# A change to a kernel

A Trainium2 kernel in raw Bass. Each change is traced through the code before it is run; then its result is given, and at the end why.

## The inputs

From the reference program:

~~~python
kernel_name = 'mk_seq_postln_d1_jaxref_r8_f053d9'
~~~

The reference program's inputs, by name, type and shape:

~~~text
L0_attn_q: float32 [4, 512, 128]
L0_attn_Wq: float32 [128, 128]
L0_attn_Wk: float32 [128, 128]
L0_attn_Wv: float32 [128, 128]
L0_attn_Wo: float32 [128, 128]
L0_attn_bo: float32 [128]
L0_ffn_Wqkv: float32 [6, 128, 3072]
L0_ffn_q_scale: float32 [6, 64]
L0_ffn_k_scale: float32 [6, 64]
L0_ffn_Wo: float32 [6, 1024, 128]
L0_ffn_ln_g: float32 [6, 128]
L0_ffn_ln_b: float32 [6, 128]
L0_ffn_W1: float32 [6, 128, 682]
L0_ffn_b1: float32 [6, 682]
L0_ffn_W2: float32 [6, 341, 128]
L0_ffn_b2: float32 [6, 128]
~~~

## The kernel

This version passes the check below. Parts that the changes do not touch are left out, as marked.

~~~python
from contextlib import ExitStack
import numpy as np
import concourse.bass as bass
from concourse import mybir
F32 = mybir.dt.float32
BF16 = mybir.dt.bfloat16
F16 = mybir.dt.float16
U16 = mybir.dt.uint16
ALU = mybir.AluOpType
ACT = mybir.ActivationFunctionType
AX = mybir.AxisListType
P = 128
B, L, C = 4, 512, 128
TPB = L // P
TPL = B * TPB
LN_EPS = 1e-5
XW = L + 8
AH, AD = 16, 8
AROWS = 64 + 36
SLOPE_PARTS = [1 if (h + 1) * 8 % AH == 0 else 2 for h in range(AH)]
STEPS = 4 * 3
DEPTH = 6
TILES = DEPTH * TPL
HEADS, DH = 16, 64
INNER = HEADS * DH
PAIRS = HEADS // 2
WIN = 32
WPT = P // WIN
FF = int(C * 4 * 2 / 3)
FCH = -(-FF // P)
BIAS = 2 * FF + FCH * P
FFN_COLS = BIAS + 2 * FCH + 3
STAGED = 3
GH = 4
GROUPS = HEADS // GH
UNITS = DEPTH * B
QUARTERS = UNITS * GROUPS
LAG_FF = 7
STEPS_ALL = QUARTERS + 9
def alibi_attention(nc, args, state, first_weights):
    x, eye, wqkvT, woT, bo, q_const, k_const, relu_const, slope_const = args
    x_shift, x1_tok, ident, identb, halfneg, eps = state
    with ExitStack() as ctx:
        def sb(name, shape, dt=F32):
            return ctx.enter_context(nc.sbuf_tensor(name, shape, dt))
        def sem(name):
            return ctx.enter_context(nc.semaphore(name))
# ... lines 48 to 76 left out
        max_bank = [ctx.enter_context(nc.psum_tensor(f"a_max{i}", [P, L], F32)) for i in range(2)]
        sT_bank = ctx.enter_context(nc.psum_tensor("a_sT", [P, 4, L], F32))
        o_bank = ctx.enter_context(nc.psum_tensor("a_o", [P, L], F32))
        misc = ctx.enter_context(nc.psum_tensor("a_misc", [P, TPB, P], F32))
# ... lines 81 to 83 left out
        turnq_mm, turnk_mm, qT_ok, kT_ok, p1_mm, max_ok, m_ok, m_mm, mT_ok, mrow_ok = map(
            sem, ["a_turnq_mm", "a_turnk_mm", "a_qT_ok", "a_kT_ok", "a_p1_mm", "a_max_ok", "a_m_ok", "a_m_mm",
                  "a_mT_ok", "a_mrow_ok"])
        sT_mm, exp_ok, o_mm, oT_ok, back_mm, rden_ok, o_ok, oc_mm, oc_ok, y_mm = map(
            sem, ["a_sT_mm", "a_exp_ok", "a_o_mm", "a_oT_ok", "a_back_mm", "a_rden_ok", "a_o_ok", "a_oc_mm", "a_oc_ok",
                  "a_y_mm"])
# ... lines 90 to 92 left out
        def upto(eng, s, b, per_batch, count):
            n = b * per_batch + count
            if isinstance(n, int) and n <= 0:
                return
            eng.wait_ge(s, n)
        def run(batch, eng, tail):
            batch(0, False, True)
            with eng.Fori(1, B - 1) as b:
                batch(b, True, True)
            batch(B - 1, True, False)
            if tail is not None:
                tail(B - 1)
        def rows(b):
            return x1_tok[:, bass.ds(b * TPB, TPB), :]
# ... lines 107 to 120 left out
            def batch(b, behind, ahead):
                for g in range(4):
                    upto(sp, mT_ok, b, 4, g + 1)
                    for piece in range(3):
                        sp.dma_start(qT[48 + piece:49 + piece, 4 * g:4 * g + 4, :], mT[4 * piece:4 * piece + 4, :]
                                     ).then_inc(mrow_ok, 16)
# ... lines 127 to 129 left out
        def _(pe):
            def first_pass(b, g, units):
                for unit in units:
                    i, h, u = unit // 4, 4 * g + unit % 4, 16 * g + unit
                    upto(pe, max_ok, b, 64, u - 1)
                    out = max_bank[u % 2]
                    pe.matmul(out[:], qT[:, h, i * P:(i + 1) * P], kT[:, h, :], start=True, stop=True)
                    for piece in range(SLOPE_PARTS[h]):
                        last = pe.matmul(out[:, i * P:(i + 1) * P], relu_sb[:, 0, :], slope_sb[:, h, piece, :],
                                         start=False, stop=True, skip_group_check=True)
                    last.then_inc(p1_mm, 1)
# ... lines 141 to 155 left out
            def scores(b, g, j, half):
                if j == 0 and half == 0:
                    pe.wait_ge(mrow_ok, (b * 4 + g + 1) * 48)
                u = 8 * g + 2 * j + half
                upto(pe, exp_ok, b, 32, u - 1)
                for n in range(2):
                    h = 4 * g + 2 * half + n
# ... lines 163 to 168 left out
            def weigh(b, g, j):
                upto(pe, exp_ok, b, 32, 8 * g + 2 * j + 2)
                if j == 0:
                    upto(pe, oT_ok, b, 4, g)
                for n in range(4):
                    last = pe.matmul(o_bank[32 * n:32 * n + 32, :], v_ext[:, j, 4 * g + n, :],
                                     prob[:, j % 2, n, :], start=(j == 0), stop=(j == TPB - 1),
                                     skip_group_check=True)
                last.then_inc(o_mm, 1)
            def turn_back(b, g):
                upto(pe, oT_ok, b, 4, g + 1)
                upto(pe, mT_ok, b, 4, g + 2 if g < 3 else 4)
                if g == 3:
                    upto(pe, o_ok, b, 4, 3)
                for t in range(TPB):
                    last = pe.matmul(misc[:, t, :], oT[:, t * P:(t + 1) * P], ident[:], start=True, stop=True,
                                     is_transpose=True)
                last.then_inc(back_mm, 1)
# ... lines 187 to 212 left out
            def turn_outputs(b):
                upto(pe, o_ok, b, 4, 4)
                for t in range(TPB):
                    last = pe.matmul(misc[:, t, :], o_tok[:, t].rearrange("p h d -> p (h d)"), ident[:],
                                     start=True, stop=True, is_transpose=True)
                last.then_inc(oc_mm, 1)
            def project_out(b):
                upto(pe, oc_ok, b, 1, 1)
                for t in range(TPB):
                    last = pe.matmul(misc[:, t, :], ocT[:, t, :], wo_sb[:], start=True, stop=True)
                last.then_inc(y_mm, 1)
            def turn_x1(b):
                upto(pe, x1_ok, b, 1, 1)
                upto(pe, sum_ok, b, 1, 1)
                for t in range(TPB):
                    last = pe.matmul(misc[:, t, :], x1[:, t, :], ident[:], start=True, stop=True, is_transpose=True)
                last.then_inc(x1T_mm, 1)
            def tail(b):
                turn_back(b, 3)
                turn_outputs(b)
                project_out(b)
                turn_x1(b)
# ... lines 235 to 285 left out
        def _(act):
            def copy(out, in_):
                return act.activation(out, in_, ACT.Copy)
            def turned_x(b):
                act.wait_ge(xT_mm, b + 1)
                if b > 1:
                    act.wait_ge(qkv_mm, b - 1)
                copy(xT[:, b % 2], misc[:]).then_inc(xT_ok, 1)
            def projections(b):
                act.wait_ge(qkv_mm, b + 1)
                copy(qkv[:, b * TPB:b * TPB + 2, :], sT_bank[:, 0:2, 0:3 * C]).then_inc(qkv_ok, 1)
            def tail(b):
                upto(act, oc_mm, b, 1, 1)
                upto(act, y_mm, b, 1, 0)
                copy(ocT[:], misc[:]).then_inc(oc_ok, 1)
            def batch(b, behind, ahead):
                if behind:
                    tail(b - 1)
                upto(act, o_mm, b, 16, 0)
                copy(v_ext[:, :, :, 0:AD], qkv[:, bass.ds(b * TPB, TPB), 2 * C:3 * C].rearrange(
                    "p t (h d) -> p t h d", d=AD)).then_inc(v_ok, 1)
                upto(act, m_mm, b, 4, 1)
                copy(mT[:], turned_maxima).then_inc(mT_ok, 1)
                for g in range(4):
                    for j in range(TPB):
                        for half in range(2):
# ... lines 312 to 314 left out
                            act.activation(prob[:, j % 2, 2 * half:2 * half + 2, :],
                                           sT_bank[:, 2 * half:2 * half + 2, :], ACT.Exp).then_inc(exp_ok, 1)
                    if g < 3:
                        upto(act, m_mm, b, 4, g + 2)
                        copy(mT[:], turned_maxima).then_inc(mT_ok, 1)
                    upto(act, o_mm, b, 16, 4 * g + 4)
                    upto(act, back_mm, b, 4, g)
                    copy(oT[:], o_bank[:]).then_inc(oT_ok, 1)
            turned_maxima = misc[0:12, 0:2, :].bitcast(BF16).rearrange("p a n -> p (a n)")
            act.wait_ge(loaded, 16 * 9)
# ... lines 325 to 340 left out
            def times(out, in_, n):
                ones = factor[:, n:n + 1].unsqueeze(2).unsqueeze(3).broadcast_to([P, TPB, AH, AD])
                return pool.tensor_tensor(out, in_, ones, ALU.mult)
            def split(b, part, tok, slots):
                def heads(ap):
                    return ap.rearrange("p t (h d) -> p t h d", d=AD)
                def place(n):
                    return tok[:, :, :, n * AD:(n + 1) * AD]
# ... lines 349 to 363 left out
            def tail(b):
                upto(pool, mv_ok, b, 1, 1)
                upto(pool, x1_ok, b, 1, 0)
                pool.tensor_tensor(rstd[:], mv[:, :, 1], eps[:, 0:TPB], ALU.add).then_inc(eps_ok, 1)
                upto(pool, eps_ok, b, 1, 1)
                pool.tensor_tensor(rstd[:], rstd[:], halfneg[:, 0:TPB], ALU.pow).then_inc(rstd_ok, 1)
            def batch(b, behind, ahead):
                upto(pool, qkv_ok, b, 0 if behind else 2, 2 * B if behind else 2)
                upto(pool, turnk_mm, b, 4, 0)
                split(b, 0, q_tok, ((0, 1, 4), (2, 3), (5,)))
                split(b, 1, k_tok, ((0, 2, 5), (1, 3), (4,)))
                if behind:
                    tail(b - 1)
# ... lines 377 to 379 left out
        def _(dve):
            def maxima(b, g, units):
                for unit in units:
                    u = 16 * g + unit
                    upto(dve, p1_mm, b, 64, u + 1)
                    if unit == 0:
                        upto(dve, m_ok, b, 4, g)
                    dve.tensor_reduce(negmax[:, unit // 4, unit % 4:unit % 4 + 1], max_bank[u % 2][:], AX.X, ALU.max,
                                      negate=True).then_inc(max_ok, 1)
            def split_maxima(b, g):
                upto(dve, max_ok, b, 64, 16 * g + 16)
                upto(dve, m_mm, b, 4, g)
                n = 3 * g
                dve.tensor_copy(m_tok[:, :, 0, :], negmax[:]).then_inc(step_ok, 1)
                upto(dve, step_ok, b, STEPS, n + 1)
                dve.tensor_tensor(m_rest[:], negmax[:], m_tok[:, :, 0, :], ALU.subtract).then_inc(step_ok, 1)
                upto(dve, step_ok, b, STEPS, n + 2)
                dve.tensor_copy(m_tok[:, :, 1, :], m_rest[:]).then_inc(step_ok, 1)
                upto(dve, step_ok, b, STEPS, n + 3)
                dve.tensor_tensor(m_tok[:, :, 2, :], m_rest[:], m_tok[:, :, 1, :], ALU.subtract).then_inc(m_ok, 1)
            def divide(b, g):
                upto(dve, back_mm, b, 4, g + 1)
                upto(dve, o_ok, b, 4, g)
                src = misc[:].rearrange("p t (h n) -> p t h n", n=32)
                dve.reciprocal(rden[:], src[:, :, :, AD]).then_inc(rden_ok, 1)
                upto(dve, rden_ok, b, 4, g + 1)
                if g == 0:
                    upto(dve, oc_mm, b, 1, 0)
                dve.tensor_tensor(o_tok[:, :, 4 * g:4 * g + 4, :], src[:, :, :, 0:AD],
                                  rden[:].unsqueeze(3).broadcast_to([P, TPB, 4, AD]), ALU.mult).then_inc(o_ok, 1)
            def projections(b):
                dve.wait_ge(qkv_mm, b + 1)
                dve.tensor_copy(qkv[:, b * TPB + 2:(b + 1) * TPB, :], sT_bank[:, 2:4, 0:3 * C]).then_inc(qkv_ok, 1)
            def turned(b, n):
                for turned_to, bank, mm, ok in ((qT, max_bank[0], turnq_mm, qT_ok), (kT, max_bank[1], turnk_mm, kT_ok)):
                    upto(dve, mm, b, 4, n + 1)
                    for a in range(2):
                        src = bank[64 * a:64 * a + 64, :].bitcast(BF16).rearrange("p (k l) -> p k l", k=2)
                        last = dve.tensor_copy(turned_to[0:64, 4 * n + a:4 * n + a + 3:2, :], src)
                    last.then_inc(ok, 1)
            def statistics(b):
                upto(dve, y_mm, b, 1, 1)
                dve.tensor_tensor(total[:], misc[:], rows(b), ALU.add).then_inc(sum_ok, 1)
                upto(dve, sum_ok, b, 1, 1)
# ... lines 424 to 435 left out
            def normalize(b):
                upto(dve, rstd_ok, b, 1, 1)
                upto(dve, x1T_mm, b, 1, 0)
                for t in range(TPB):
                    last = dve.tensor_scalar(x1[:, t, :], total[:, t, :], mv[:, t, 0:1], rstd[:, t:t + 1],
                                             ALU.subtract, ALU.mult)
                last.then_inc(x1_ok, 1)
                upto(dve, x1_ok, b, 1, 1)
                dve.tensor_scalar(rows(b), x1[:], 1.0, None, ALU.mult)
            def shifted(b):
                upto(dve, x1T_mm, b, 1, 1)
                flat = misc[:].rearrange("p t n -> p (t n)")
                dve.tensor_copy(x_shift[0:64, bass.ds(b * XW, L)], flat[0:64])
                dve.tensor_copy(x_shift[64:P, bass.ds(b * XW + 1, L)], flat[64:P]).then_inc(xw_ok, 1)
            def tail(b):
                divide(b, 3)
                statistics(b)
                normalize(b)
                shifted(b)
# ... lines 455 to 494 left out
def value_half(wv_in, k, wqkv, layer, a):
    to = wv_in[:, k].rearrange("p (q a d) -> p a q d", a=2, d=DH)[:, a]
    at = 2 * INNER + a * (INNER // 2)
    return to, wqkv[layer][:, at:at + INNER // 2].rearrange("p (q d) -> p q d", d=DH)
def fold_values(nc, wqkv, wo, wv_in, wo_in, loaded, wvo, ident):
    with ExitStack() as ctx:
        wvT = ctx.enter_context(nc.sbuf_tensor("wvT", [P, 2, PAIRS, P], F32))
        turned = ctx.enter_context(nc.psum_tensor("v_turned", [P, PAIRS, P], F32))
        folded = [ctx.enter_context(nc.psum_tensor(f"v_folded{a}", [P, PAIRS, P], F32)) for a in range(2)]
        turn_mm, wvT_ok, fold_mm, even_ok, odd_ok = (
            ctx.enter_context(nc.semaphore(n)) for n in ("v_turn_mm", "wvT_ok", "fold_mm", "wvo_even_ok", "wvo_odd_ok"))
        block = ctx.enter_context(nc.Block())
        @block.sync
        def _(sp):
            for l in range(STAGED, DEPTH):
                k = l % STAGED
                sp.wait_ge(fold_mm, l - STAGED + 1)
                for a in range(2):
                    sp.dma_start(*value_half(wv_in, k, wqkv, l, a)).then_inc(loaded[k], 16)
                sp.dma_start(wo_in[:, k], wo[l]).then_inc(loaded[k], 16)
        @block.tensor
        def _(pe):
            def turn(l):
                pe.wait_ge(loaded[l % STAGED], 48 * (l // STAGED + 1))
                if l:
                    pe.wait_ge(wvT_ok, l)
                for p in range(PAIRS):
                    last = pe.matmul(turned[:, p, :], wv_in[:, l % STAGED, p * P:(p + 1) * P], ident[:], start=True, stop=True, is_transpose=True)
                last.then_inc(turn_mm, 1)
# ... lines 524 to 537 left out
        def _(act):
            for l in range(DEPTH):
                act.wait_ge(turn_mm, l + 1)
                if l > 1:
                    act.wait_ge(fold_mm, l - 1)
                act.activation(wvT[:, l % 2], turned[:], ACT.Copy).then_inc(wvT_ok, 1)
                if l:
                    act.wait_ge(fold_mm, l)
                    act.activation(wvo[:, l - 1, 0:HEADS:2, :], folded[0][:], ACT.Copy).then_inc(even_ok, 1)
            act.wait_ge(fold_mm, DEPTH)
            act.activation(wvo[:, DEPTH - 1, 0:HEADS:2, :], folded[0][:], ACT.Copy).then_inc(even_ok, 1)
        @block.vector
        def _(dve):
            for l in range(DEPTH):
                dve.wait_ge(fold_mm, l + 1)
                dve.tensor_copy(wvo[:, l, 1:HEADS:2, :], folded[1][:]).then_inc(odd_ok, 1)
def projection_block(wqk, wqkv, layer, part, half):
    to = wqk[:, layer % 2, part, half, :].rearrange("p (h d) -> p h d", d=DH // 2)
    columns = wqkv[layer][:, part * INNER:(part + 1) * INNER].rearrange("p (h g d) -> p g h d", g=2, d=DH // 2)
    return to, columns[:, half]
def local_layers(nc, args, state, held):
# ... lines 559 to 561 left out
    with ExitStack() as ctx:
        def sb(name, shape, dt=F32):
            return ctx.enter_context(nc.sbuf_tensor(name, shape, dt))
        def ps(name, shape):
            return ctx.enter_context(nc.psum_tensor(name, shape, F32))
        def sem(name):
            return ctx.enter_context(nc.semaphore(name))
# ... lines 569 to 575 left out
        same_head = sb("same_head", [P, P])
        pick_head = sb("pick_head", [P, GH])
        sq = sb("sq", [P, 2, L])
        sumk = sb("sumk", [P, L])
        sumq = sb("sumq", [P, L])
        rk = sb("rk", [P, L])
        rq = sb("rq", [P, 2, TPB * GH])
        rq8 = sb("rq8", [P, 2, TPB * GH])
        pk = sb("pk", [P, 4, L])
        pq = sb("pq", [P, 4, L])
# ... lines 586 to 588 left out
        kpad = sb("kpad", [P, 2, 2, WIN + L])
        s_in = sb("s_in", [P, 2, TPB * GH, 2 * WIN])
        s_max = sb("s_max", [P, TPB * GH])
        lower = sb("lower", [P, 2, TPB * GH])
        prob = sb("prob", [P, 2, TPB * GH, 2 * WIN])
        den = sb("den", [P, TPB * GH])
        rden = sb("rden", [P, TPB * GH])
        pT = sb("pT", [P, 2, 2, TPB * GH, WIN])
        zT = sb("zT", [P, 2, WPT, TPB, GH, WIN])
        xk_own = sb("xk_own", [P, 2, TPB, P])
        xk_prev = sb("xk_prev", [P, 2, TPB, P])
# ... lines 600 to 604 left out
        hid = sb("hid", [P, FCH, L])
        bank_a = ps("bank_a", [P, 2, L])
        bank_z = ps("bank_z", [P, WPT, L])
        bank_y = ps("bank_y", [P, L])
        bank_f = ps("bank_f", [P, L])
        const_in, const_ok, prev_zero, kpad_zero = map(sem, ["const_in", "const_ok", "prev_zero", "kpad_zero"])
        k_mm, q_mm, sumk_mm, sumq_mm, s_mm, z_mm, y_mm = map(
            sem, ["k_mm", "q_mm", "sumk_mm", "sumq_mm", "s_mm", "z_mm", "y_mm"])
        xk_mm, xt_mm, xnT_mm, gate_mm, lin_mm, ff_mm = map(
            sem, ["xk_mm", "xt_mm", "xnT_mm", "gate_mm", "lin_mm", "ff_mm"])
        sqk_ok, sqq_ok, lnk_ok, rk_ok, lnq_ok, rq_ok, exp_ok, z01_ok, z23_ok, xk_ok, xnT_ok, gelu_ok = map(
            sem, ["sqk_ok", "sqq_ok", "lnk_ok", "rk_ok", "lnq_ok", "rq_ok", "exp_ok", "z01_ok", "z23_ok", "xk_ok",
                  "xnT_ok", "gelu_ok"])
        sqk0_ok, sqq0_ok, pk2_ok, pq2_ok = map(sem, ["sqk0_ok", "sqq0_ok", "pk2_ok", "pq2_ok"])
        pk_ok, pq_ok, floor_ok, den_ok, rden_ok, pT_ok, mask_ok, max_ok, rq8_ok, lower_ok = map(
            sem, ["pk_ok", "pq_ok", "floor_ok", "den_ok", "rden_ok", "pT_ok", "mask_ok", "max_ok", "rq8_ok", "lower_ok"])
        xa_ok, xf_ok, bn_ok, mv_ok, xn_ok, hid_ok = map(sem, ["xa_ok", "xf_ok", "bn_ok", "mv_ok", "xn_ok", "hid_ok"])
        sumk_ok, sumq_ok, rotk_ok, kfin_ok, qfin_ok, pn_ok, eps_ok, rstd_ok = map(
            sem, ["sumk_ok", "sumq_ok", "rotk_ok", "kfin_ok", "qfin_ok", "pn_ok", "eps_ok", "rstd_ok"])
        kpad_in, qpair_in, prev_in = sem("kpad_in"), sem("qpair_in"), sem("prev_in")
        def after(eng, s, n, each=1):
            if n >= 0:
                eng.wait_ge(s, (n + 1) * each)
        def quarter(n):
            return 0 <= n < QUARTERS
        def unit_at(s, stage):
            u, left = divmod(s - LAG_FF - stage, GROUPS)
            return u if left == 0 and 0 <= u < UNITS else None
        def rows_at(s):
            u, left = divmod(s - 1, GROUPS)
            return u if left == 0 and 0 <= u < UNITS else None
        def layer_of(u):
            return u // B
        def cols(u, lo=0, hi=P, shift=0):
            at = (u % B) * XW + shift
            return x_shift[lo:hi, at:at + L]
        def tile_cols(u, t):
            at = (u % B) * XW + t * P
            return x_shift[:, at:at + P]
        block = ctx.enter_context(nc.Block())
        @block.sync
        def _(sp):
            for hh in range(GH):
                for part in range(2):
                    for half in range(2):
                        at = 2 * part * DH + half * (DH // 2)
                        sp.dma_start(scale_sb[32 * hh:32 * hh + 32, 2 * part + half, :],
                                     qk_scales.rearrange("a (l n) -> (a n) l", l=DEPTH)[at:at + DH // 2], allow_slow_non_contiguous=True
                                     ).then_inc(const_in, 16)
            sp.dma_start(rot_sb[:], rot_base).then_inc(const_in, 16)
            sp.dma_start(mask_sb[:], masks).then_inc(const_in, 16)
            def load_projection(layer):
                for part in range(2):
                    for half in range(2):
                        sp.dma_start(*projection_block(wqk_sb, wqkv, layer, part, half)).then_inc(qk_loaded, 16)
            def step(s):
                n = s
                if quarter(n):
                    after(sp, qfin_ok, n)
                    after(sp, s_mm, n - 1)
                    for p in range(2):
                        for half in range(2):
                            sp.dma_start(qpair[64 * half:64 * half + 64, p, :],
                                         qfin[64 * p:64 * p + 64, half, :]).then_inc(qpair_in, 16)
                    after(sp, kfin_ok, n)
                    for hh in range(GH):
                        p, e = hh // 2, hh % 2
                        for half in range(2):
                            to = 64 * half + 32 * e
                            sp.dma_start(kpad[to:to + 32, p, e, WIN:WIN + L],
                                         kfin[32 * hh:32 * hh + 32, half, :]).then_inc(kpad_in, 16)
                u = rows_at(s)
                if u is not None:
                    after(sp, xk_ok, u)
                    after(sp, z_mm, 4 * (u - 2) + 3)
                    sp.dma_start(xk_prev[WIN:P, u % 2], xk_own[0:P - WIN, u % 2]).then_inc(prev_in, 16)
                    sp.dma_start(xk_prev[0:WIN, u % 2, 1:TPB], xk_own[P - WIN:P, u % 2, 0:TPB - 1]).then_inc(prev_in, 16)
                layer, left = divmod(s, 16)
                if left == 2 and layer + 1 < DEPTH:
                    after(sp, q_mm, 16 * layer - 1)
                    load_projection(layer + 1)
                layer, left = divmod(s - 4 * B - LAG_FF - 2, 16)
                if left == 0 and 0 <= layer < DEPTH - 1:
                    after(sp, xf_ok, B * layer + B - 1)
                    sp.dma_start(ffn_sb[:], ffn[layer + 1]).then_inc(ffn_loaded, 16)
            sp.wait_ge(prev_zero, 1)
            sp.wait_ge(kpad_zero, 1)
            for s in range(STEPS_ALL):
                step(s)
        @block.tensor
        def _(pe):
            def project(n, part, mm):
                u, g = divmod(n, GROUPS)
                for half in range(2):
                    last = pe.matmul(bank_a[:, half, :],
                                     wqk_sb[:, layer_of(u) % 2, part, half, g * P:(g + 1) * P], cols(u),
                                     start=True, stop=True)
                last.then_inc(mm, 1)
            def weigh_rows(n):
                u = n // GROUPS
                for t in range(TPB):
                    for c, rows in enumerate((xk_prev, xk_own)):
                        for w in range(WPT):
                            at = slice(WIN * w, WIN * w + WIN)
                            last = pe.matmul(bank_z[:, w, t * P:(t + 1) * P], rows[at, u % 2, t, :],
                                             pT[at, n % 2, c, t * GH:(t + 1) * GH, :].rearrange("p h q -> p (h q)"),
                                             start=(c == 0), stop=(c == 1), skip_group_check=True)
                last.then_inc(z_mm, 1)
            def project_out(n):
                u, g = divmod(n, GROUPS)
                for hh in range(GH):
                    last = pe.matmul(bank_y[:].rearrange("p (t w q) -> p t w q", w=WPT, q=WIN),
                                     wvo[:, layer_of(u), GH * g + hh, :],
                                     zT[:, n % 2, :, :, hh, :].rearrange("p w t q -> p t w q"),
                                     start=(g == 0 and hh == 0), stop=(g == GROUPS - 1 and hh == GH - 1),
                                     skip_group_check=True)
                last.then_inc(y_mm, 1)
            def scores(n):
                for t in range(TPB):
                    for p in range(2):
                        for w in range(WPT):
                            at = t * P + w * WIN
                            c = (t % 2) * 2 * P + p * P
                            last = pe.matmul(bank_z[WIN * w:WIN * w + WIN, t // 2, c:c + P],
                                             qpair[:, p, at:at + WIN],
                                             kpad[:, p, :, at:at + 2 * WIN], start=True, stop=True,
                                             skip_group_check=True)
                last.then_inc(s_mm, 1)
            def first_half(out, u, half, j):
                n = min(P, FF - j * P)
                return pe.matmul(out[0:n, :], w1_sb[:, half * FF + j * P:half * FF + j * P + n], xnT[:],
                                 start=True, stop=True)
            def turn(out, tiles, mm):
                for t in range(TPB):
                    last = pe.matmul(out[:, t * P:(t + 1) * P], tiles(t), ident[:], start=True, stop=True,
                                     is_transpose=True)
                last.then_inc(mm, 1)
            def step(s):
                n, c, e, h = s, s - 1, s - 3, s - 4
                u_sum, u_back, u_gate, u_lin, u_out = (unit_at(s, k) for k in (1, 2, 3, 4, 5))
                u_rows = rows_at(s)
                if quarter(n):
                    after(pe, qk_loaded, layer_of(n // GROUPS), 64)
                    after(pe, sqq_ok, n - 1)
                    after(pe, pq_ok, n - 1)
                    after(pe, xf_ok, n // GROUPS - B)
                    project(n, 1, k_mm)
                if quarter(h):
                    after(pe, z01_ok, h)
                    after(pe, z23_ok, h)
                    if h % GROUPS == 0:
                        after(pe, xa_ok, h // GROUPS - 1)
                    project_out(h)
                if quarter(n):
                    after(pe, sqk_ok, n)
                    after(pe, pk_ok, n)
                    project(n, 0, q_mm)
                for stage, back, ok in ((2, 0, xn_ok), (2, 1, xnT_ok), (3, 1, gelu_ok), (4, 1, hid_ok), (5, 1, xf_ok)):
                    v = unit_at(s - back, stage)
                    if v is not None:
                        after(pe, ok, v)
                if rows_at(s - 1) is not None:
                    after(pe, xk_ok, rows_at(s - 1))
                if quarter(e):
                    after(pe, pT_ok, e)
                    after(pe, mask_ok, min(c - 1, QUARTERS - 1))
                    after(pe, xk_ok, e // GROUPS)
                    after(pe, prev_in, e // GROUPS, 32)
                    weigh_rows(e)
                if quarter(n):
                    after(pe, sumk_ok, n)
                    after(pe, lnq_ok, n - 1)
                    pe.matmul(bank_f[:], same_head[:], sumk[:], start=True, stop=True).then_inc(sumk_mm, 1)
                if quarter(c):
                    after(pe, kpad_in, c, 128)
                    after(pe, qpair_in, c, 64)
                    after(pe, z01_ok, min(c - 2, QUARTERS - 1))
                    scores(c)
                if quarter(n):
                    after(pe, sumq_ok, n)
                    after(pe, floor_ok, n)
                    for t in range(TPB):
                        last = pe.matmul(bank_f[:, t * GH:(t + 1) * GH], sumq[:, t * P:(t + 1) * P], pick_head[:],
                                         start=True, stop=True, skip_group_check=True)
                    last.then_inc(sumq_mm, 1)
                if quarter(e):
                    after(pe, z23_ok, e)
                if u_sum is not None:
                    after(pe, xa_ok, u_sum)
                    turn(bank_z[:, 2, :], lambda t: tile_cols(u_sum, t), xt_mm)
                if u_rows is not None:
                    turn(bank_z[:, 2, :], lambda t: tile_cols(u_rows, t), xk_mm)
                if u_back is not None:
                    after(pe, xn_ok, u_back)
                    turn(bank_z[:, 3, :], lambda t: xn[:, t, :], xnT_mm)
                if u_gate is not None:
                    after(pe, ffn_loaded, layer_of(u_gate), 16)
                    after(pe, xnT_ok, u_gate)
                    first_half(bank_z[:, 2, :], u_gate, 1, 0)
                    first_half(bank_z[:, 3, :], u_gate, 1, 1)
                    after(pe, lnq_ok, min(n, QUARTERS - 1))
                    first_half(bank_f, u_gate, 1, 2).then_inc(gate_mm, 1)
                if u_lin is not None:
                    after(pe, gelu_ok, u_lin)
                    first_half(bank_z[:, 2, :], u_lin, 0, 0)
                    first_half(bank_z[:, 3, :], u_lin, 0, 1)
                    after(pe, lnq_ok, min(n, QUARTERS - 1))
                    first_half(bank_f, u_lin, 0, 2).then_inc(lin_mm, 1)
                if u_out is not None:
                    after(pe, hid_ok, u_out)
                    for j in range(FCH):
                        m = min(P, FF - j * P)
                        last = pe.matmul(bank_z[:, 3, :], w2_sb[0:m, j * P:(j + 1) * P], hid[0:m, j, :],
                                         start=(j == 0), stop=(j == FCH - 1))
                    last.then_inc(ff_mm, 1)
            pe.wait_ge(const_ok, 1)
            for s in range(STEPS_ALL):
                step(s)
        @block.scalar
        def _(act):
            def copy(out, in_):
                return act.activation(out, in_, ACT.Copy)
            def exponentials(n, lo, hi):
                for i in range(lo, hi):
                    last = act.activation(prob[:, n % 2, i, :], s_in[:, n % 2, i, :], ACT.Exp,
                                          bias=lower[:, n % 2, i:i + 1], scale=rq8[:, n % 2, i:i + 1])
                return last
            def step(s):
                n, c, d, e = s, s - 1, s - 2, s - 3
                u_back, u_gelu = unit_at(s, 2), unit_at(s, 4)
                u_rows = rows_at(s)
                if quarter(d):
                    after(act, lower_ok, d)
                    after(act, pT_ok, d - 2)
                    after(act, den_ok, d - 2)
                    exponentials(d, 0, 5)
                if quarter(n):
                    after(act, k_mm, n)
                    after(act, sumq_ok, n - 1)
                    act.activation(sq[:, 0, :], bank_a[:, 0, :], ACT.Square).then_inc(sqk0_ok, 1)
                if quarter(d):
                    exponentials(d, 5, 8)
                if quarter(n):
                    after(act, pk2_ok, n)
                    act.activation(sq[:, 1, :], bank_a[:, 1, :], ACT.Square).then_inc(sqk_ok, 1)
                if u_gelu is not None:
                    act.preload_act_table(ACT.Gelu)
                    after(act, gate_mm, u_gelu)
                    after(act, ff_mm, u_gelu - 1)
                    for j, bank in ((2, bank_f), (0, bank_z[:, 2, :]), (1, bank_z[:, 3, :])):
                        m = min(P, FF - j * P)
                        last = act.activation(hid[0:m, j, :], bank[0:m, :], ACT.Gelu, bias=b_gate[0:m, j:j + 1])
                    last.then_inc(gelu_ok, 1)
                    act.preload_act_table_set("natural_log_exp_and_others")
                if quarter(d):
                    exponentials(d, 8, 11)
                if quarter(n):
                    after(act, q_mm, n)
                    after(act, sumk_ok, n)
                    act.activation(sq[:, 0, :], bank_a[:, 0, :], ACT.Square).then_inc(sqq0_ok, 1)
                    after(act, pq2_ok, n)
                    act.activation(sq[:, 1, :], bank_a[:, 1, :], ACT.Square).then_inc(sqq_ok, 1)
                if quarter(d):
                    exponentials(d, 11, TPB * GH).then_inc(exp_ok, 1)
                if quarter(e):
                    after(act, z_mm, e)
                    after(act, y_mm, e - 2)
                    z = zT[:, e % 2].rearrange("p w t h q -> p w (t h q)")
                    copy(z[:, 0:2, :], bank_z[:, 0:2, :]).then_inc(z01_ok, 1)
                    copy(z[:, 2:4, :], bank_z[:, 2:4, :]).then_inc(z23_ok, 1)
                if quarter(n):
                    after(act, floor_ok, n)
                    act.activation(rk[:], rk[:], ACT.Ln).then_inc(lnk_ok, 1)
                    after(act, lnk_ok, n)
                    act.activation(rk[:], rk[:], ACT.Exp, scale=-0.5).then_inc(rk_ok, 1)
                    after(act, sumq_mm, n)
                    after(act, rq8_ok, n - 2)
                    act.activation(rq[:, n % 2], bank_f[:, 0:TPB * GH], ACT.Ln, bias=tiny[:]).then_inc(lnq_ok, 1)
                    after(act, lnq_ok, n)
                    act.activation(rq[:, n % 2], rq[:, n % 2], ACT.Exp, scale=-0.5).then_inc(rq_ok, 1)
                if u_rows is not None:
                    after(act, xk_mm, u_rows)
                    after(act, z_mm, 4 * (u_rows - 2) + 3)
                    copy(xk_own[:, u_rows % 2].rearrange("p t c -> p (t c)"), bank_z[:, 2, :]).then_inc(xk_ok, 1)
                if u_back is not None:
                    after(act, ffn_loaded, layer_of(u_back), 16)
                    after(act, xnT_mm, u_back)
                    after(act, lin_mm, u_back - 1)
                    act.activation(xnT[:], bank_z[:, 3, :], ACT.Identity, bias=ln_b, scale=ln_g).then_inc(xnT_ok, 1)
            act.preload_act_table_set("natural_log_exp_and_others")
            act.wait_ge(const_ok, 1)
            for s in range(STEPS_ALL):
                step(s)
        @block.gpsimd
        def _(pool):
            def step(s):
                n, e = s, s - 3
                u_back = unit_at(s, 2)
                if quarter(e):
                    after(pool, rden_ok, e)
                    pool.tensor_tensor(prob[:, e % 2], prob[:, e % 2],
                                       rden[:].unsqueeze(2).broadcast_to([P, TPB * GH, 2 * WIN]),
                                       ALU.mult).then_inc(pn_ok, 1)
                if u_back is not None:
                    after(pool, mv_ok, u_back)
                    after(pool, xn_ok, u_back - 1)
                    pool.tensor_tensor(rstd[:], mv[:, :, 1], eps[:, 0:TPB], ALU.add).then_inc(eps_ok, 1)
                    after(pool, eps_ok, u_back)
                    pool.tensor_tensor(rstd[:], rstd[:], halfneg[:, 0:TPB], ALU.pow).then_inc(rstd_ok, 1)
                if quarter(n):
                    after(pool, sqk_ok, n)
                    after(pool, sumk_mm, n - 1)
                    pool.tensor_tensor(sumk[:], sq[:, 0, :], sq[:, 1, :], ALU.add).then_inc(sumk_ok, 1)
                    after(pool, pk_ok, n)
                    pool.tensor_tensor(pk[:, 0, :], pk[:, 0, :], pk[:, 1, :], ALU.subtract)
                    pool.tensor_tensor(pk[:, 2, :], pk[:, 2, :], pk[:, 3, :], ALU.add).then_inc(rotk_ok, 1)
                    after(pool, sqq_ok, n)
                    after(pool, sumq_mm, n - 1)
                    pool.tensor_tensor(sumq[:], sq[:, 0, :], sq[:, 1, :], ALU.add).then_inc(sumq_ok, 1)
                    after(pool, pq_ok, n)
                    after(pool, qpair_in, n - 1, 64)
                    pool.tensor_tensor(qfin[:, 0, :], pq[:, 0, :], pq[:, 1, :], ALU.subtract)
                    pool.tensor_tensor(qfin[:, 1, :], pq[:, 2, :], pq[:, 3, :], ALU.add).then_inc(qfin_ok, 1)
                    after(pool, rk_ok, n)
                    after(pool, rotk_ok, n)
                    after(pool, kpad_in, n - 1, 128)
                    pool.tensor_tensor(kfin[:, 0, :], rk[:], pk[:, 0, :], ALU.mult)
                    pool.tensor_tensor(kfin[:, 1, :], rk[:], pk[:, 2, :], ALU.mult).then_inc(kfin_ok, 1)
            pool.memset(tiny[:], 1e-37)
            pool.memset(same_head[:], 0.0)
            pool.memset(pick_head[:], 0.0)
            pool.memset(xk_prev[:].rearrange("p a t c -> p (a t c)"), 0.0).then_inc(prev_zero, 1)
            pool.wait_ge(prev_zero, 1)
            for hh in range(GH):
                pool.memset(same_head[32 * hh:32 * hh + 32, 32 * hh:32 * hh + 32], 1.0)
                last = pool.memset(pick_head[32 * hh:32 * hh + 32, hh:hh + 1], 1.0)
            last.then_inc(const_ok, 1)
            for s in range(STEPS_ALL):
                step(s)
        @block.vector
        def _(dve):
            def factors(n, part):
                layer = layer_of(n // GROUPS)
                first, second = (scale_sb[:, 2 * part + half, layer:layer + 1] for half in range(2))
                return first, second, rot_sb[:, 2 * part, :], rot_sb[:, 2 * part + 1, :]
            def second_products(n, part, out):
                first, second, cos, sin = factors(n, part)
                dve.scalar_tensor_tensor(out[:, 1, :], bank_a[:, 1, :], second, sin, ALU.mult, ALU.mult)
                return dve.scalar_tensor_tensor(out[:, 2, :], bank_a[:, 1, :], second, cos, ALU.mult, ALU.mult)
            def first_products(n, part, out):
                first, second, cos, sin = factors(n, part)
                dve.scalar_tensor_tensor(out[:, 0, :], bank_a[:, 0, :], first, cos, ALU.mult, ALU.mult)
                return dve.scalar_tensor_tensor(out[:, 3, :], bank_a[:, 0, :], first, sin, ALU.mult, ALU.mult)
            def step(s):
                n, c, d, e = s, s - 1, s - 2, s - 3
                u_add, u_sum, u_back, u_lin, u_out = (unit_at(s, k) for k in (0, 1, 2, 4, 5))
                if quarter(n):
                    after(dve, k_mm, n)
                    after(dve, kfin_ok, n - 1)
                    second_products(n, 1, pk).then_inc(pk2_ok, 1)
                    after(dve, sqk0_ok, n)
                    first_products(n, 1, pk).then_inc(pk_ok, 1)
                if quarter(e):
                    after(dve, pn_ok, e)
                    after(dve, z_mm, e - 2)
                    dve.transpose(pT[:, e % 2].rearrange("p k h q -> p h k q"),
                                  prob[:, e % 2].rearrange("p h (k n) -> p h k n", n=WIN)).then_inc(pT_ok, 1)
                if u_back is not None:
                    after(dve, rstd_ok, u_back)
                    after(dve, xnT_mm, u_back - 1)
                    for t in range(TPB):
                        last = dve.tensor_scalar(xn[:, t, :], bank_z[:, 2, t * P:(t + 1) * P], mv[:, t, 0:1],
                                                 rstd[:, t:t + 1], ALU.subtract, ALU.mult)
                    last.then_inc(xn_ok, 1)
                if u_add is not None:
                    after(dve, y_mm, 4 * u_add + 3)
                    lo, hi = cols(u_add, 0, 64), cols(u_add, 64, P, 1)
                    dve.tensor_tensor(lo, bank_y[0:64, :], lo, ALU.add)
                    dve.tensor_tensor(hi, bank_y[64:P, :], hi, ALU.add).then_inc(xa_ok, 1)
                if quarter(n):
                    after(dve, q_mm, n)
                    after(dve, qfin_ok, n - 1)
                    second_products(n, 0, pq).then_inc(pq2_ok, 1)
                    after(dve, sqq0_ok, n)
                    first_products(n, 0, pq).then_inc(pq_ok, 1)
                    after(dve, sumk_mm, n)
                    after(dve, kfin_ok, n - 1)
                    dve.tensor_scalar(rk[:], bank_f[:], 1e-24, None, ALU.max).then_inc(floor_ok, 1)
                if quarter(d):
                    after(dve, exp_ok, d)
                    dve.tensor_reduce(den[:], prob[:, d % 2], AX.X, ALU.add).then_inc(den_ok, 1)
                    after(dve, den_ok, d)
                    after(dve, pn_ok, d - 1)
                    dve.reciprocal(rden[:], den[:]).then_inc(rden_ok, 1)
                if quarter(c):
                    after(dve, s_mm, c)
                    after(dve, exp_ok, c - 2)
                    dve.tensor_tensor(s_in[:, c % 2, 0:8, :], bank_z[:, 0, :].rearrange("p (h n) -> p h n", n=2 * WIN),
                                      mask_sb[:], ALU.add)
                    dve.tensor_tensor(s_in[:, c % 2, 8:16, :],
                                      bank_z[:, 1, :].rearrange("p (h n) -> p h n", n=2 * WIN),
                                      mask_sb[:, 4:5, :].broadcast_to([P, 8, 2 * WIN]), ALU.add).then_inc(mask_ok, 1)
                    after(dve, mask_ok, c)
                    dve.tensor_reduce(s_max[:], s_in[:, c % 2], AX.X, ALU.max, negate=True).then_inc(max_ok, 1)
                    after(dve, rq_ok, c)
                    dve.tensor_scalar(rq8[:, c % 2], rq[:, c % 2], 1e12, 8.0, ALU.min, ALU.mult).then_inc(rq8_ok, 1)
                    after(dve, max_ok, c)
                    after(dve, rq8_ok, c)
                    dve.tensor_tensor(lower[:, c % 2], s_max[:], rq8[:, c % 2], ALU.mult).then_inc(lower_ok, 1)
                if u_sum is not None:
                    after(dve, xt_mm, u_sum)
                    after(dve, xn_ok, u_sum - 1)
                    for t in range(TPB):
                        last = dve.bn_stats(stats[:, t, :], bank_z[:, 2, t * P:(t + 1) * P])
                    last.then_inc(bn_ok, 1)
                    after(dve, bn_ok, u_sum)
                    for t in range(TPB):
                        last = dve.bn_aggr(mv[:, t, :], stats[:, t, :])
                    last.then_inc(mv_ok, 1)
                if u_lin is not None:
                    after(dve, lin_mm, u_lin)
                    for j, bank in enumerate((bank_z[:, 2, :], bank_z[:, 3, :], bank_f)):
                        m = min(P, FF - j * P)
                        last = dve.scalar_tensor_tensor(hid[0:m, j, :], bank[0:m, :], b_lin[0:m, j:j + 1],
                                                        hid[0:m, j, :], ALU.add, ALU.mult)
                    last.then_inc(hid_ok, 1)
                if u_out is not None:
                    after(dve, ff_mm, u_out)
                    lo, hi = cols(u_out, 0, 64), cols(u_out, 64, P, 1)
                    dve.scalar_tensor_tensor(lo, bank_z[0:64, 3, :], b2_sb[0:64], lo, ALU.add, ALU.add)
                    dve.scalar_tensor_tensor(hi, bank_z[64:P, 3, :], b2_sb[64:P], hi, ALU.add,
                                             ALU.add).then_inc(xf_ok, 1)
            dve.memset(kpad[:].rearrange("p a b n -> p (a b n)"), 0.0).then_inc(kpad_zero, 1)
            dve.wait_ge(const_in, 16 * 18)
            for s in range(STEPS_ALL):
                step(s)
def last_norm(nc, out, x_shift, x1_tok, ident, halfneg, eps):
    out_v = out.rearrange("b (t p) c -> b p t c", p=P)
    with ExitStack() as ctx:
        def sb(name, shape, dt=F32):
            return ctx.enter_context(nc.sbuf_tensor(name, shape, dt))
        def sem(name):
            return ctx.enter_context(nc.semaphore(name))
        feat = sb("feat", [P, TPB, P])
        total = sb("total", [P, TPB, P])
        stats = sb("f_stats", [P, TPB, 6])
        mv = sb("f_mv", [P, TPB, 2])
        rstd = sb("f_rstd", [P, TPB])
        y = sb("f_y", [P, B, TPB, P])
        turned = ctx.enter_context(nc.psum_tensor("f_turned", [P, TPB, P], F32))
        feat_ok, turn_mm, sum_ok, bn_ok, mv_ok, eps_ok, rstd_ok, y_ok, stored = map(
            sem, ["feat_ok", "turn_mm", "sum_ok", "f_bn_ok", "f_mv_ok", "f_eps_ok", "f_rstd_ok", "f_y_ok", "stored"])
        block = ctx.enter_context(nc.Block())
        @block.scalar
        def _(act):
            for b in range(B):
                if b:
                    act.wait_ge(turn_mm, b)
                act.activation(feat[0:64].rearrange("p t n -> p (t n)"), x_shift[0:64, b * XW:b * XW + L], ACT.Copy)
                act.activation(feat[64:P].rearrange("p t n -> p (t n)"), x_shift[64:P, b * XW + 1:b * XW + 1 + L],
                               ACT.Copy).then_inc(feat_ok, 1)
        @block.tensor
        def _(pe):
            for b in range(B):
                pe.wait_ge(feat_ok, b + 1)
                if b:
                    pe.wait_ge(sum_ok, b)
                for t in range(TPB):
                    last = pe.matmul(turned[:, t, :], feat[:, t, :], ident[:], start=True, stop=True,
                                     is_transpose=True)
                last.then_inc(turn_mm, 1)
# ... lines 1076 to 1096 left out
        def _(pool):
            for b in range(B):
                pool.wait_ge(mv_ok, b + 1)
                if b:
                    pool.wait_ge(y_ok, b)
                pool.tensor_tensor(rstd[:], mv[:, :, 1], eps[:], ALU.add).then_inc(eps_ok, 1)
                pool.wait_ge(eps_ok, b + 1)
                pool.tensor_tensor(rstd[:], rstd[:], halfneg[:, 0:TPB], ALU.pow).then_inc(rstd_ok, 1)
        @block.sync
        def _(sp):
            for b in range(B):
                sp.wait_ge(y_ok, b + 1)
                sp.dma_start(out_v[b], y[:, b]).then_inc(stored, 16)
            sp.wait_ge(stored, 16 * B)
def bf16_bits(a):
    return (np.ascontiguousarray(a, dtype=np.float32).view(np.uint32) >> 16).astype(np.uint16)
def rotary_base():
    half = np.arange(0, DH, 2, dtype=np.float32)
    inv_freq = (np.float32(1.0) / np.power(np.float32(10000.0), half / np.float32(DH))).astype(np.float32)
    t = np.arange(L, dtype=np.float32)
    freqs = t[:, None] * inv_freq[None, :]
    base = (half + np.float32(0.4 * DH)) / np.float32(1.4 * DH)
    power = (t - L // 2) / np.float32(WIN // 2)
    scale = np.power(base[None, :], power[:, None]).astype(np.float32)
    cos, sin = np.cos(freqs), np.sin(freqs)
    inv = np.float32(1.0) / scale
    rows = np.stack([cos * scale, sin * scale, cos * inv, sin * inv]).astype(np.float32)
    return np.ascontiguousarray(np.tile(rows.transpose(2, 0, 1), (GH, 1, 1)))
def window_masks():
    i = np.arange(P)[:, None] % WIN
    j = np.arange(2 * WIN)[None, :]
    ok = (j >= i) & (j <= i + WIN)
    first = ok & ~((np.arange(P)[:, None] < WIN) & (j < WIN))
    low = np.float32(-(2.0 ** 100))
    return np.stack([np.where(m, np.float32(0), low) for m in [first] * GH + [ok] * GH], 1).astype(np.float32)
def three_parts(a):
    out, a = [], np.asarray(a, dtype=np.float64)
    for _ in range(3):
        part = (a.astype(np.float32).view(np.uint32) & np.uint32(0xFFFF0000)).view(np.float32)
        out.append(part)
        a = a - part
    return out
def alibi_slopes():
    start = 2.0 ** (-2.0 ** (-(np.log2(AH) - 3)))
    return np.array([start * start ** i for i in range(AH)], dtype=np.float32)
# ... lines 1142 to 1159 left out
def alibi_inside():
    k, m = np.arange(P)[:, None], np.arange(P)[None, :]
    relu = np.stack([np.maximum(m - k, 0), np.maximum(k - m, 0)], 1).astype(np.float16).view(np.uint16)
    value = -2.0 * alibi_slopes().astype(np.float64)
    high = value.astype(np.float16)
    low = (value - high).astype(np.float16)
    diag = np.eye(P)[:, None, None, :] * np.stack([high, low], 1)[None, :, :, None]
    return relu, diag.astype(np.float16).view(np.uint16)
def attention_then_local_layers(nc, A, out):
    with ExitStack() as ctx:
        def sb(name, shape, dt=F32):
            return ctx.enter_context(nc.sbuf_tensor(name, shape, dt))
# ... lines 1172 to 1178 left out
        wv_in = staging.enter_context(nc.sbuf_tensor("wv_in", [P, STAGED, INNER], F32, side="right"))
        wo_in = staging.enter_context(nc.sbuf_tensor("wo_in", [P, STAGED, PAIRS * P], F32, side="right"))
        qk_loaded, ffn_loaded = (ctx.enter_context(nc.semaphore(n)) for n in ("qk_loaded", "ffn_loaded"))
        vo_loaded = [ctx.enter_context(nc.semaphore(f"vo{k}_loaded")) for k in range(STAGED)]
# ... lines 1183 to 1202 left out
    def swapped(a):
        return np.concatenate([a[:, DH // 2:], a[:, :DH // 2]], -1)
# ... lines 1205 to 1226 left out
def kernel(**inputs):
    import concourse.bacc as bacc
    from concourse.bass_utils import run_bass_kernel_spmd
    nc = bacc.Bacc("TRN2", target_bir_lowering=False, num_devices=1)
    arrays = {f"in_{n}": v for n, v in laid_out({n: np.asarray(v) for n, v in inputs.items()}).items()}
    A = {n[3:]: nc.dram_tensor(n, v.shape, mybir.dt.from_np(v.dtype), kind="ExternalInput").ap()
         for n, v in arrays.items()}
    out = nc.dram_tensor("out_0", (B, L, C), F32, kind="ExternalOutput").ap()
    attention_then_local_layers(nc, A, out)
    r = run_bass_kernel_spmd(nc, [arrays], core_ids=[0])
    return r.results[0]["out_0"]
~~~

## The check

Each version is built for the chip and then run in the instruction-level simulator with its race detector on. The run must end, and the outputs must be finite and agree with the reference within bounds. A version can fail by a data race, a semaphore race, a deadlock, NaN or inf, wrong values, a read of memory that it has not written, or a refusal by the build. The simulator fills memory that was never written with NaN and refuses most reads of bytes that still belong to an earlier tile.

## Change 1, to the kernel above

~~~diff
--- before.py
+++ after.py
@@ -847,6 +847,20 @@
                 if quarter(n):
                     after(act, pk2_ok, n)
                     act.activation(sq[:, 1, :], bank_a[:, 1, :], ACT.Square).then_inc(sqk_ok, 1)
+                if quarter(d):
+                    exponentials(d, 8, TPB * GH).then_inc(exp_ok, 1)
+                if quarter(n):
+                    after(act, q_mm, n)
+                    after(act, sumk_ok, n)
+                    act.activation(sq[:, 0, :], bank_a[:, 0, :], ACT.Square).then_inc(sqq0_ok, 1)
+                    after(act, pq2_ok, n)
+                    act.activation(sq[:, 1, :], bank_a[:, 1, :], ACT.Square).then_inc(sqq_ok, 1)
+                if quarter(e):
+                    after(act, z_mm, e)
+                    after(act, y_mm, e - 2)
+                    z = zT[:, e % 2].rearrange("p w t h q -> p w (t h q)")
+                    copy(z[:, 0:2, :], bank_z[:, 0:2, :]).then_inc(z01_ok, 1)
+                    copy(z[:, 2:4, :], bank_z[:, 2:4, :]).then_inc(z23_ok, 1)
                 if u_gelu is not None:
                     act.preload_act_table(ACT.Gelu)
                     after(act, gate_mm, u_gelu)
@@ -856,22 +870,6 @@
                         last = act.activation(hid[0:m, j, :], bank[0:m, :], ACT.Gelu, bias=b_gate[0:m, j:j + 1])
                     last.then_inc(gelu_ok, 1)
                     act.preload_act_table_set("natural_log_exp_and_others")
-                if quarter(d):
-                    exponentials(d, 8, 11)
-                if quarter(n):
-                    after(act, q_mm, n)
-                    after(act, sumk_ok, n)
-                    act.activation(sq[:, 0, :], bank_a[:, 0, :], ACT.Square).then_inc(sqq0_ok, 1)
-                    after(act, pq2_ok, n)
-                    act.activation(sq[:, 1, :], bank_a[:, 1, :], ACT.Square).then_inc(sqq_ok, 1)
-                if quarter(d):
-                    exponentials(d, 11, TPB * GH).then_inc(exp_ok, 1)
-                if quarter(e):
-                    after(act, z_mm, e)
-                    after(act, y_mm, e - 2)
-                    z = zT[:, e % 2].rearrange("p w t h q -> p w (t h q)")
-                    copy(z[:, 0:2, :], bank_z[:, 0:2, :]).then_inc(z01_ok, 1)
-                    copy(z[:, 2:4, :], bank_z[:, 2:4, :]).then_inc(z23_ok, 1)
                 if quarter(n):
                     after(act, floor_ok, n)
                     act.activation(rk[:], rk[:], ACT.Ln).then_inc(lnk_ok, 1)
~~~

### Trace

1. The diff has two hunks, both in `step` of the `@block.scalar` stream.
 - Hunk one inserts, before the Gelu block, one run of `exponentials(d, 8, TPB * GH)` with `exp_ok`, the two query squares (`q_mm`, `sumk_ok`, `pq2_ok` waits; `sqq0_ok`, `sqq_ok` increments; `bank_a`, `sq`), and the two `zT` copies (`z_mm`, `y_mm` waits; `z01_ok`, `z23_ok` increments; `bank_z`).
 - Hunk two removes the same work after the Gelu block, where the exponentials were split 8 to 11 and 11 to 16. No shape, slot, wait operand or count changes.

2. Exponentials first. Old calls covered i = 8..10 and 11..15; the new call covers 8..15 of `prob[:, d % 2]`. `exp_ok` still rises once per d, on i = 15. The waits `lower_ok`, `pT_ok`, `den_ok` already stand before `exponentials(d, 0, 5)`, so the new call needs no new wait. DVE's `after(dve, exp_ok, d)` is now met before the query squares of the step. Does any reader use it as proof of those squares? DVE guards `bank_a` products with `sqq0_ok`, Pool guards `sq` with `sqq_ok`, and PE guards the next projection with `after(pe, sqq_ok, n - 1)`. The uses are separate.

3. Query squares. ACT waits for `q_mm` n + 1. PE issues `project(n, 0, q_mm)` after `sqk_ok` and `pk_ok`, both raised without the moved lines. `after(act, sumk_ok, n)` protects `sq[:, 0, :]` from being overwritten before Pool's key sum, and travels with the write. `pq2_ok` comes from DVE after `q_mm`. In steps without Gelu the sequence is unchanged except for the merged exponentials.

4. When does Gelu first run? `u_gelu = unit_at(s, 4)` takes `divmod(s - 7 - 4, 4)`, so s = 11 gives unit 0, s = 15 unit 1, and so on to s = 103 for unit 23. At s = 11: n = 11, d = 9, e = 8, h = 7. Gelu waits `gate_mm` >= 1, raised by PE at the end of step 10, where `unit_at(10, 3)` is 0.

5. The copies now stand before Gelu. Question: can `z_mm` reach its value first? At s = 11 ACT executes `after(act, z_mm, e)` with e = 8, so it needs `z_mm` >= 9. The only increment is in `weigh_rows`, once per quarter, and the ninth is `weigh_rows(8)` in PE step 11.

6. PE step 11 before `weigh_rows(8)`. It does `project(11, 1, k_mm)`, `project_out(7)` and `project(11, 0, q_mm)`, then the loop of stage waits. The entry `(3, 1, gelu_ok)` computes `unit_at(10, 3)`: `divmod(10 - 7 - 3, 4)` is (0, 0), so v = 0 and PE executes `after(pe, gelu_ok, 0)`, i.e. `gelu_ok` >= 1. That wait precedes `weigh_rows(e)`, and exists because `weigh_rows` writes all of `bank_z`, planes 2 and 3 included, where the gate results lie.

7. Who raises `gelu_ok`? Only `last.then_inc(gelu_ok, 1)` in the Gelu block on ACT, now placed after the copy that needs `z_mm` >= 9. The Trainium skill's PSUM page describes the ScalarE queue as strict FIFO, and its TensorE page has matmuls start and complete in program order, so neither engine passes its blocked instruction. The circle is: ACT copy waits for `weigh_rows(8)`; PE holds `weigh_rows(8)` until `gelu_ok` is 1; Gelu sits behind the ACT copy. `z_mm` stays at 8 and `gelu_ok` at 0.

8. Could an earlier fault occur in steps 0 to 10? There `u_gelu` is None. The order of copies after squares, and of both before the `rk` logarithm, is the old one. At step 3, e = 0, PE's stage waits have no unit: `unit_at(2, 3)` is None. `z_mm` reaches 1 and ACT's copy proceeds. At step 10, e = 7, `unit_at(9, 3)` is None and `z_mm` reaches 8. The remaining stage waits there concern `xn_ok` and `xnT_ok`, with producers that do not sit behind the moved block of the same step. For step 11 the entry `(2, 1, xnT_ok)` gives `unit_at(10, 2)`, whose difference is 1, so None.

9. The activation-table placement around Gelu is intact: `preload_act_table_set` follows it, and the moved Exp and Square calls run before the switch. The partly omitted regions contain no piece of this circle; all its lines are printed.

10. Forecast: the run should stop at step 11, unit 0, with ACT waiting for `z_mm` 9 and PE for `gelu_ok` 1. The cycle follows from program order alone, holds on every schedule, and no earlier race was found to outrank it.

Verdict before the run: it deadlocks (chance of passing: 2 in 100).

### Result

The version deadlocked.

~~~text
DeadlockException: Deadlock detected!
simulate(): machine quiescent with 5 timeline(s) still parked — deadlock:
  Core 0: PE waits for ACT, ACT waits for PE.
  The program has branches, so an instruction said to be still to come may never run.
  Core 0: PE is stuck at I-6742 (EventSemaphore, just before kernel.py:709): gelu_ok (Sem179) is 0 and must be >= 1. ACT I-16416 (Activation, kernel.py:870) would add 1, but comes 6 instructions after I-16409, where ACT is stuck; 23 more instructions would add to it.
  Core 0: ACT is stuck at I-16409 (EventSemaphore, just before kernel.py:826): z_mm (Sem160) is 8 and must be >= 9. PE I-6775 (Matmult, kernel.py:709) would add 1, but comes 33 instructions after I-6742, where PE is stuck; 87 more instructions would add to it.
  Core 0: SP is stuck at I-4419 (DMACopy, kernel.py:667): s_mm (Sem159) is 10 and must be >= 11. PE I-6813 (Matmult, kernel.py:728) would add 1, but comes 68 instructions after I-6742, where PE is stuck; 85 more instructions would add to it.
  Core 0: DVE is stuck at I-22772 (EventSemaphore, just before kernel.py:990): sumk_mm (Sem157) is 11 and must be >= 12. PE I-6778 (Matmult, kernel.py:777) would add 1, but comes 35 instructions after I-6742, where PE is stuck; 84 more instructions would add to it.
  Core 0: PL is stuck at I-20567 (EventSemaphore, just before kernel.py:929): rk_ok (Sem171) is 11 and must be >= 12. ACT I-16421 (Activation, kernel.py:877) would add 1, but comes 9 instructions after I-16409, where ACT is stuck; 84 more instructions would add to it.
~~~

## Trying a fix

Steps 5 to 7 found this fault: PE I-6742 has gelu_ok 0 and needs 1, while ACT I-16409 has z_mm 8 and needs 9. A repair can put only the `zT` copies back behind Gelu; dropping PE's wait would expose unread gate results in `bank_z`.

~~~diff
--- before.py
+++ after.py
@@ -856,10 +856,4 @@
                     after(act, pq2_ok, n)
                     act.activation(sq[:, 1, :], bank_a[:, 1, :], ACT.Square).then_inc(sqq_ok, 1)
-                if quarter(e):
-                    after(act, z_mm, e)
-                    after(act, y_mm, e - 2)
-                    z = zT[:, e % 2].rearrange("p w t h q -> p w (t h q)")
-                    copy(z[:, 0:2, :], bank_z[:, 0:2, :]).then_inc(z01_ok, 1)
-                    copy(z[:, 2:4, :], bank_z[:, 2:4, :]).then_inc(z23_ok, 1)
                 if u_gelu is not None:
                     act.preload_act_table(ACT.Gelu)
@@ -871,4 +865,10 @@
                     last.then_inc(gelu_ok, 1)
                     act.preload_act_table_set("natural_log_exp_and_others")
+                if quarter(e):
+                    after(act, z_mm, e)
+                    after(act, y_mm, e - 2)
+                    z = zT[:, e % 2].rearrange("p w t h q -> p w (t h q)")
+                    copy(z[:, 0:2, :], bank_z[:, 0:2, :]).then_inc(z01_ok, 1)
+                    copy(z[:, 2:4, :], bank_z[:, 2:4, :]).then_inc(z23_ok, 1)
                 if quarter(n):
                     after(act, floor_ok, n)
~~~

Gelu now needs only `gate_mm` and `ff_mm` from earlier steps, so `gelu_ok` releases `weigh_rows` before the copies wait. The merged exponentials and query squares stay ahead of Gelu. Their new risk is a wait behind `gelu_ok`, but PE issues `project(n, 0, q_mm)` before its stage waits, and `sumk_ok` and `pq2_ok` do not need this step's Gelu. Explicit `gelu_ok` waits still protect `bank_z` and `bank_f`; no count changes. Chance of passing: 95 in 100.

The patched version passed the check.

The run confirms that Gelu ahead of the `zT` copies cures the fault; the patched version was not run on a chip. The merged exponentials and query squares stay ahead of Gelu; only the copies' earlier place is given up. The forecast's "needs only `gate_mm` and `ff_mm` from earlier steps" is false as written: Gelu also stands behind this step's `k_mm`, `pk2_ok`, `q_mm`, `sumk_ok` and `pq2_ok` waits, none of which needs the increment of `gelu_ok` that this step's Gelu makes.

## Why change 1 failed

The rule is that each engine's stream blocks in program order at an unmet wait, so an increment that a peer needs first must stand ahead of the wait for that peer's answer. It follows from the code and from the strict FIFO that the PSUM page gives ScalarE. Before the change the Gelu block stood ahead of the `zT` copies. A chip would hang too (not run).

The trace in hindsight. Steps 5 to 7 decided it, and the result bears them out.

Step 8's "remaining stage waits there concern `xn_ok` and `xnT_ok`" holds over steps 0 to 10, but not for step 10 alone. At s = 10 `unit_at(10, 2)` leaves 1 and `unit_at(9, 2)` is 0, so only `(2, 1, xnT_ok)` is active; `xn_ok` was awaited in the stage loop at s = 9. The conclusion stands either way.

The deadlock left open whether later steps held a race. The patched version ran to its end with the race detector on and none was reported, which speaks for its own order of the copies and Gelu.

To carry over. When a block that holds a wait is moved ahead of another block on the same engine, check whether the engine that answers the wait first needs, directly or through another engine, an increment from the block that was crossed, at each step where both blocks are active, beginning with the first.
